# A change to a kernel

A Trainium2 kernel in Tile. Each change is traced through the code before it is run; then its result is given, and at the end why.

## The inputs

The reference program's inputs, by name, type and shape:

~~~text
L0_attn_a_resid: float32 [4, 1024, 256]
L0_attn_a_norm_w: float32 [256]
L0_attn_a_skip_w: float32 [512, 256]
L0_attn_a_in_w: float32 [512, 256]
L0_attn_a_conv_w: float32 [512, 4]
L0_attn_a_conv_b: float32 [512]
L0_attn_a_wd1: float32 [128, 512]
L0_attn_a_wd2: float32 [512, 128]
L0_attn_a_wd2_b: float32 [512]
L0_attn_a_wB: float32 [16, 512]
L0_attn_a_wC: float32 [16, 512]
L0_attn_a_A_log: float32 [512, 16]
L0_attn_a_W_D: float32 [512]
L0_attn_a_out_w: float32 [256, 512]
L0_attn_b_Wq: float32 [256, 256]
L0_attn_b_Wk: float32 [256, 256]
L0_attn_b_Wv: float32 [256, 256]
L0_attn_b_Wu: float32 [256, 256]
L0_attn_b_Wo: float32 [256, 256]
L0_ffn_W_q: float32 [256, 128]
L0_ffn_keys: float32 [2, 64, 64]
L0_ffn_down_embed: float32 [512, 256]
L0_ffn_up_embed: float32 [512, 256]
L0_ffn_gate_w: float32 [256, 1024]
L0_ffn_up_w: float32 [256, 1024]
L0_ffn_down_w: float32 [1024, 256]
~~~

## The kernel

This version passes the check below. Parts that the changes do not touch are left out, as marked.

~~~python
from contextlib import ExitStack
from types import SimpleNamespace
import numpy as np
import concourse.bacc as bacc
import concourse.bass as bass
import concourse.tile as tile
from concourse import mybir
from concourse.bass_utils import run_bass_kernel_spmd
from concourse.masks import make_identity
F32 = mybir.dt.float32
AF = mybir.ActivationFunctionType
ALU = mybir.AluOpType
AX = mybir.AxisListType
PSUM = bass.MemoryType.PSUM
DRAM = bass.MemoryType.DRAM
P = 128
B, L, D = 4, 1024, 256
NT = B * L
KD = D // P
G = 512
NG = NT // G
TG = G // P
E, N, R, KC = 512, 16, 128, 4
EC = E // P
NEXP, NKEY, TOPK, INTER = 512, 64, 8, 1024
XC = NEXP // P
IC = INTER // P
HEADS, DH = 16, 16
EPS = 1e-5
class Pinned:
    def __init__(self, tc, eng):
        self.tc, self.eng = tc, eng
    def __getattr__(self, name):
        f = getattr(self.eng, name)
        def call(*args, **kw):
            return self.tc.keep_in_program_order(f(*args, **kw))
        return call
class Net:
    def __init__(self, ctx, tc, io):
        self.tc, self.nc, self.io = tc, tc.nc, io
        nc = self.nc
        self.const = ctx.enter_context(tc.tile_pool(name="const", bufs=1))
        self.small = ctx.enter_context(tc.tile_pool(name="small", bufs=4))
        self.ident = self.const.tile([P, P], F32, tag="ident", name="ident")
        make_identity(nc, self.ident)
        self.eps = self.const.tile([P, 1], F32, tag="eps", name="eps")
        nc.vector.memset(self.eps, EPS)
        self.mhalf = self.const.tile([P, 1], F32, tag="mhalf", name="mhalf")
        nc.vector.memset(self.mhalf, -0.5)
    def load(self, pool, name, shape, src=None, eng=None):
        t = pool.tile(shape, F32, tag=f"w_{name}", name=f"w_{name}")
        (eng or self.nc.scalar).dma_start(out=t, in_=self.io[name] if src is None else src)
        return t
    def load_rows(self, pool, name, k, m, eng=None):
        src = self.io[name].rearrange("(k p) m -> p k m", p=P)
        return self.load(pool, name, [P, k, m], src, eng)
    def layernorm(self, g, out):
        nc, xg = self.nc, self.x[g]
        st = self.small.tile([P, TG, 6], F32, tag="bnst", name="bnst")
        mv = self.small.tile([P, TG, 2], F32, tag="bnmv", name="bnmv")
# ... lines 61 to 63 left out
        ri = self.small.tile([P, TG], F32, tag="ri", name="ri")
# ... lines 65 to 71 left out
    def transposed(self, pool, src, k):
        ps = pool.tile([P, G], F32, tag="mm", name="tr")
        for t in range(TG):
            self.nc.tensor.transpose(
                ps[:, t * P : (t + 1) * P], src[:, t, k * P : (k + 1) * P], self.ident
            )
        return ps
    def product(self, pool, pairs, m=P, n=G, tag="mm"):
        ps = pool.tile([m, n], F32, tag=tag, name="ps")
        for i, (lhsT, rhs) in enumerate(pairs):
            self.nc.tensor.matmul(
                ps, lhsT=lhsT, rhs=rhs, start=i == 0, stop=i == len(pairs) - 1
            )
        return ps
    def ssm(self, xs, hs, behind):
# ... lines 87 to 90 left out
        with ExitStack() as ctx:
            dram = ctx.enter_context(tc.tile_pool(name="ssm_dram", bufs=2, space=DRAM))
            late = ctx.enter_context(tc.tile_pool(name="ssm_late", bufs=1, side="right"))
            late2 = ctx.enter_context(tc.tile_pool(name="ssm_late2", bufs=2, side="right"))
            late3 = ctx.enter_context(tc.tile_pool(name="ssm_late3", bufs=3, side="right"))
            late4 = ctx.enter_context(tc.tile_pool(name="ssm_late4", bufs=4, side="right"))
            mm = ctx.enter_context(
                tc.tile_pool(name="ssm_mm", bufs=3, space=PSUM, side="right")
            )
            scan = ctx.enter_context(ExitStack())
            wp = scan.enter_context(tc.tile_pool(name="ssm_w", bufs=1))
            one = scan.enter_context(tc.tile_pool(name="ssm_one", bufs=1))
            two = scan.enter_context(tc.tile_pool(name="ssm_two", bufs=2))
            hp = scan.enter_context(tc.tile_pool(name="ssm_h", bufs=2, space=PSUM))
            ap = scan.enter_context(tc.tile_pool(name="ssm_a", bufs=3, space=PSUM))
            xw, gates, norms, bcds = {}, {}, {}, {}
            ended, gated_all, stored = {-2, -1}, {-2, -1}, set()
            def load_x(g):
                xw[g] = late4.tile([P, TG, D], F32, tag="x", name="xw")
                if g:
                    sp.dma_start(out=xw[g], in_=xv[g])
                else:
                    for t in range(TG):
                        sp.dma_start(out=xw[g][:, t, :], in_=xv[g][:, t, :])
            def weights(name):
                t = one.tile([P, KD, E], F32, tag="w4", name=name)
                sp.dma_start(out=t, in_=io[name].rearrange("(k p) m -> p k m", p=P))
                return t
            load_x(0)
            in_w0 = weights("in_wT")
            skip_w0 = late.tile([P, IC, G], F32, tag="av", name="skip_w0")[:, :KD, :]
            sp.dma_start(out=skip_w0, in_=io["skip_wT"].rearrange("(k p) m -> p k m", p=P))
            load_x(1)
            conv_w = self.load(wp, "conv_w", [P, EC, KC])
# ... lines 125 to 130 left out
            a_log = self.load(wp, "A_log", [P, EC, N])
            w_d_col = self.load(wp, "W_D", [P, EC])
            out_w = self.load_rows(late, "out_wT", EC, D)
            down_w = self.load_rows(late, "down_w", IC, D)
            a_neg = wp.tile([P, EC, N], F32, tag="a_neg", name="a_neg")
            state = wp.tile([P, EC, N], F32, tag="state", name="state")
            carry = wp.tile([P, EC, KC - 1], F32, tag="carry", name="carry")
            def rsqrt(out, v):
                pool.tensor_scalar(out, v, EPS, None, ALU.add)
                pool.tensor_tensor(out, out, self.mhalf.to_broadcast(list(out.shape)), ALU.pow)
            def moments(g):
                mv = late2.tile([P, TG, 2], F32, tag="mv", name="mv")
                for t in range(TG):
                    st = late2.tile([P, 6], F32, tag="st", name="st")
                    dve.bn_stats(st, xw[g][:, t, :])
                    dve.bn_aggr(mv[:, t, :], st)
                return mv
            def shift(s, mean, name):
                b = late2.tile([P, TG], F32, tag=name, name=name)
                pool.tensor_tensor(b, mean, s, ALU.mult)
                pool.tensor_scalar(b, b, -1.0, None, ALU.mult)
                return b
            def statistics(g):
                mv = moments(g)
                mean, var = mv[:, :, 0], mv[:, :, 1]
                yield
                s1 = late4.tile([P, TG], F32, tag="s1", name="s1")
                s2 = late4.tile([P, TG], F32, tag="s2", name="s2")
                rsqrt(s1, var)
                yield
                pool.tensor_tensor(s2, s1, s1, ALU.mult)
                pool.tensor_tensor(s2, s2, var, ALU.mult)
                rsqrt(s2, s2)
                yield
                pool.tensor_tensor(s2, s2, s1, ALU.mult)
                b1, b2 = shift(s1, mean, f"b1{g % 2}"), shift(s2, mean, f"b2{g % 2}")
                pool.tensor_scalar(s1, s1, 1.0, None, ALU.add)
                norms[g] = s1, b1, s2, b2
                yield
            def mul(ps, pairs, first=True, last=True):
                for i, (lhsT, rhs) in enumerate(pairs):
                    pe.matmul(
                        ps, lhsT=lhsT, rhs=rhs, start=first and i == 0,
                        stop=last and i == len(pairs) - 1,
                    )
            def bank(shape, name):
                return mm.tile(shape, F32, tag="mm", name=name)
            def silu_gate(g):
                act.activation(gates[g], gates[g], AF.Silu)
            def turn(src, k):
                ps = bank([P, G], "tr")
                for t in range(TG):
                    pe.transpose(
                        ps[:, t * P : (t + 1) * P], src[:, t, k * P : (k + 1) * P], self.ident
                    )
                return ps
            def normalised(g, out, s, b, ts=range(TG)):
                for t in ts:
                    st, bt = s[:, t : t + 1], b[:, t : t + 1]
                    act.activation(
                        out[:, t, :], xw[g][:, t, :], AF.Identity, scale=st, bias=bt
                    )
            def evac(out, ps, scale=None, bias=None):
                if scale is not None:
                    act.activation(out, ps, AF.Copy, scale=scale)
                elif bias is not None:
                    act.activation(out, ps, AF.Identity, bias=bias)
                else:
                    act.copy(out, ps)
            def begun(xc, t):
                ps = bank([P, E], "xdT")
                for c in range(EC):
                    pe.transpose(
                        ps[:, c * P : (c + 1) * P], xc[:, c, t * P : (t + 1) * P], self.ident
                    )
                return ps
            def prepare(g, got):
# ... lines 208 to 210 left out
                rn = one.tile([P, TG, D], F32, tag="rn", name="rn")
# ... lines 212 to 215 left out
                rnT = one.tile([P, KD, G], F32, tag="rnT", name="rnT")
                evac(rnT[:, 0, :], ps, scale=norm_w[:, 0:1])
                ps = turn(rn, 1)
                xin = one.tile([P, EC, KC - 1 + G], F32, tag="xe", name="xin")
# ... lines 220 to 225 left out
                def w_in(c):
                    ps = bank([P, G], "xin")
                    mul(ps, [(in_w[:, k, c * P : (c + 1) * P], rnT[:, k, :]) for k in range(KD)])
                    return ps
                xc = one.tile([P, EC, G], F32, tag="xc", name="xc")
                begun_taps = []
                def convolve(c, ps):
                    evac(xin[:, c, KC - 1 :], ps)
                    act.activation(
                        xc[:, c, :], ps, AF.Identity, scale=conv_w[:, c, KC - 1 :],
                        bias=conv_b[:, c : c + 1],
                    )
                    begun_taps.extend((c, k) for k in range(KC - 1))
                def tap():
                    c, k = begun_taps.pop(0)
                    part, by = xin[:, c, k : k + G], conv_w[:, c, k : k + 1]
                    t = two.tile([P, G], F32, tag="tap", name="tap")
                    act.activation(t, part, AF.Copy, scale=by)
                    pool.tensor_tensor(xc[:, c, :], xc[:, c, :], t, ALU.add)
# ... lines 245 to 264 left out
                gate = late2.tile([P, EC, G], F32, tag="gate", name="gate")
                def w_skip(c):
                    ps = bank([P, G], "skip")
                    cs = slice(c * P, (c + 1) * P)
                    mul(ps, [(skip_w[:, k, cs], rnT[:, k, :]) for k in range(KD)])
                    return ps
# ... lines 271 to 286 left out
                dt1 = one.tile([P, G], F32, tag="db", name="dt1")
# ... lines 288 to 290 left out
                def z(c):
                    ps = bank([P, G], "z")
                    mul(ps, [(wd2[:, c * P : (c + 1) * P], dt1)])
                    return ps
                delta = two.tile([P, EC, G], F32, tag="delta", name="delta")
                dx = two.tile([P, EC, G], F32, tag="dx", name="dx")
                def step_sizes(c, ps):
                    evac(delta[:, c, :], ps, bias=wd2_b[:, c : c + 1])
                def by_x(c):
                    pool.tensor_tensor(dx[:, c, :], delta[:, c, :], xc[:, c, :], ALU.mult)
                def by_w_d(c):
                    evac(xc[:, c, :], xc[:, c, :], scale=w_d_col[:, c : c + 1])
                yield 1.8, 0.6
                bc = one.tile([P, EC, KC - 1 + G], F32, tag="xe", name="bc")[: 2 * N, 0, :G]
                evac(bc, ps)
                bcd = dram.tile([N, G], F32, tag="bcd", name="bcd")
# ... lines 307 to 321 left out
                cT = late2.tile([P, TG, N], F32, tag="cT", name="cT")
# ... lines 323 to 332 left out
                acc = late2.tile([P, TG, E], F32, tag="acc", name="acc")
# ... lines 334 to 345 left out
            def finish(g, acc):
                gate, xg = gates[g], xw[g]
                def turned(t):
                    ps = bank([P, EC, P], "yT")
                    for c in range(EC):
                        pe.transpose(ps[:, c, :], acc[:, t, c * P : (c + 1) * P], self.ident)
                    return ps
                yield 0.5, 0
                ps = turned(0)
                for t in range(TG):
# ... lines 356 to 358 left out
                    y = late.tile([P, EC, P], F32, tag="y", name="y")
# ... lines 360 to 371 left out
            def ask_w():
                i = asked_w[0]
                if i < NG * 2 * IC:
                    name = "gate_w" if i // IC % 2 == 0 else "up_w"
                    w = late3.tile([P, KD, P], F32, tag="gu", name=name)
                    src = io[name].rearrange("(k p) (c m) -> c p k m", p=P, m=P)
                    sp.dma_start(out=w, in_=src[i % IC])
                    ahead_w.append(w)
                    asked_w[0] += 1
            def norm(g, got):
                yield 0, 0, 0, True
                mv = moments(g)
                ri = late2.tile([P, TG], F32, tag="ri", name="ri")
# ... lines 385 to 390 left out
                if g < NG - 1:
                    ln = one.tile([P, TG, D], F32, tag="rn", name="ln")
                else:
                    ln = late4.tile([P, TG, D], F32, tag="x", name="ln")
# ... lines 395 to 398 left out
                hT = late2.tile([P, KD, G], F32, tag="hT", name="hT")
# ... lines 400 to 407 left out
            def mlp(g, hT):
                xg = xw[g]
                ups = {}
                def raised(c, ps):
                    while ups:
                        by_up(min(ups))
                    if room[0] >= 0.8:
                        ups[c] = late2.tile([P, G], F32, tag="up", name="up_v")
                        act.activation(ups[c], ps, AF.Copy, scale=0.5)
                        room[0] -= 1
                    else:
                        dve.scalar_tensor_tensor(
                            av[:, c, :], ps, 0.5, av[:, c, :], ALU.mult, ALU.mult
                        )
                def by_up(c):
                    pool.tensor_tensor(av[:, c, :], av[:, c, :], ups.pop(c), ALU.mult)
                def silu(c, ps):
                    t = late2.tile([P, G], F32, tag="up", name="tanh")
                    act.activation(t, ps, AF.Tanh, scale=0.5)
                    dve.scalar_tensor_tensor(av[:, c, :], t, 1.0, ps, ALU.add, ALU.mult)
                yield 0, 0
                av = late.tile([P, IC, G], F32, tag="av", name="av")
# ... lines 430 to 472 left out
            class Queue:
                def __init__(self):
                    self.all, self.cost = [], None
                def add(self, it):
                    self.all.append(it)
                def next_cost(self):
                    while self.cost is None and self.all:
                        self.cost = next(self.all[0], None)
                        if self.cost is None:
                            self.all.pop(0)
                    return self.cost
                def stage(self):
                    if self.next_cost() is not None:
                        self.cost = next(self.all[0], None)
                        if self.cost is None:
                            self.all.pop(0)
                def fits(self, pe_us, act_us):
                    c = self.next_cost()
                    return c is not None and c[0] <= pe_us and c[1] <= act_us
            prep, ends, mlps = Queue(), Queue(), Queue()
            def end(g):
                yield from finish(g, data[g][3])
                got = []
                yield from norm(g, got)
                mlps.add(mlp(g, *got))
            LONG, RATE, MOST = 4.0, 3.2, 4.6
            left, free, room, since, waited = [0.0], [0.0], [0.0], [9], [0]
            def tick(ahead):
                left[0] = min(left[0] + RATE, MOST)
                free[0], lump = min(free[0] + 2.7, 4.0), False
                room[0] = min(room[0] + 1.3, 1.9)
                light = all((q.next_cost() or (0, 0))[0] < 1 for q in (prep, ends))
                held = False
                for q, must in ((prep, True), (ends, False), (mlps, False), (mlps, False)):
                    c = q.next_cost()
                    if c is None or q is mlps and held:
                        continue
                    long = c[1] > LONG
                    if long and not must:
                        after = prep.next_cost()
                        if lump or since[0] < 2 or after is not None and after[1] > LONG:
                            continue
                    if len(c) > 3 and not lump and waited[0] < 2:
                        waited[0] += 1
                        continue
                    fits = c[0] <= left[0] and (c[1] <= max(free[0], 0.6) or long and free[0] > 1.0)
                    fits = fits and (len(c) < 3 or c[2] <= room[0])
                    held = held or q is ends and (c[0] > left[0] or c[0] > 0.5 and since[0] < 0)
                    if must or fits:
                        if long:
                            ahead()
                            lump, since[0] = True, -1
                        if len(c) > 3:
                            waited[0] = 0
                        q.stage()
                        left[0] -= c[0]
                        free[0] -= c[1]
                        room[0] -= c[2] if len(c) > 2 else 0
                        after = mlps.next_cost()
                        if q is mlps and (not light or c == (0, 0) or after and after[1]):
                            break
                since[0] += 1
            data = {}
            def first_group():
                mhalf = self.mhalf.to_broadcast([P, TG])
                mv = moments(0)
                mean, var = mv[:, :, 0], mv[:, :, 1]
                s1, s2 = (late4.tile([P, TG], F32, tag=n, name=n) for n in ("s1", "s2"))
                b1, b2 = (late2.tile([P, TG], F32, tag=f"{n}0", name=n) for n in ("b1", "b2"))
                dve.tensor_scalar(s1, var, EPS, None, ALU.add)
                pool.tensor_tensor(s1, s1, mhalf, ALU.pow)
                dve.tensor_tensor(s2, s1, s1, ALU.mult)
                dve.tensor_tensor(s2, s2, var, ALU.mult)
                dve.tensor_scalar(s2, s2, EPS, None, ALU.add)
                pool.tensor_tensor(s2, s2, mhalf, ALU.pow)
                dve.tensor_tensor(s2, s2, s1, ALU.mult)
                dve.scalar_tensor_tensor(b2, mean, -1.0, s2, ALU.mult, ALU.mult)
                rn = one.tile([P, TG, D], F32, tag="rn", name="rn")
                turned = [bank([P, G], "tr") for _ in range(KD)]
                for t in range(TG):
                    st, bt = s2[:, t : t + 1], b2[:, t : t + 1]
                    dve.tensor_scalar(rn[:, t, :], xw[0][:, t, :], st, bt, ALU.mult, ALU.add)
                    for k in range(KD):
                        pe.transpose(
                            turned[k][:, t * P : (t + 1) * P], rn[:, t, k * P : (k + 1) * P],
                            self.ident,
                        )
                rnT = one.tile([P, KD, G], F32, tag="rnT", name="rnT")
                dve.tensor_scalar(rnT[:, 0, :], turned[0], norm_w[:, 0:1], None, ALU.mult)
                evac(rnT[:, 1, :], turned[1], scale=norm_w[:, 1:2])
                act.activation(a_neg, a_log, AF.Exp)
                act.activation(a_neg, a_neg, AF.Copy, scale=-1.0)
                xin = one.tile([P, EC, KC - 1 + G], F32, tag="xe", name="xin")
                pool.memset(xin[:, :, : KC - 1], 0.0)
                xc = one.tile([P, EC, G], F32, tag="xc", name="xc")
                gate = late2.tile([P, EC, G], F32, tag="gate", name="gate")
                def raise_by(ps, w, c):
                    cs = slice(c * P, (c + 1) * P)
                    mul(ps, [(w[:, k, cs], rnT[:, k, :]) for k in range(KD)])
                    return ps
                def w_in(c):
                    if c < 3:
                        ps = bank([P, G], "xin")
                    else:
                        ps = hp.tile([P, G], F32, tag="hT", name="xin")
                    return raise_by(ps, in_w0, c)
                def w_skip(c):
                    if c:
                        ps = ap.tile([P, G], F32, tag="a", name="skip")
                    else:
                        ps = hp.tile([P, G], F32, tag="hT", name="skip")
                    return raise_by(ps, skip_w0, c)
                def taken(c, ps):
                    act.copy(xin[:, c, KC - 1 :], ps)
                    act.activation(
                        xc[:, c, :], ps, AF.Identity, scale=conv_w[:, c, KC - 1 :],
                        bias=conv_b[:, c : c + 1],
                    )
                    for k in range(KC - 1):
                        dve.scalar_tensor_tensor(
                            xc[:, c, :], xin[:, c, k : k + G], conv_w[:, c, k : k + 1],
                            xc[:, c, :], ALU.mult, ALU.add,
                        )
                xins = [w_in(c) for c in range(EC)]
                skips = [w_skip(0), w_skip(1)]
                taken(0, xins[0])
                taken(1, xins[1])
                sums = []
                for c in range(EC):
                    act.activation(xc[:, c, :], xc[:, c, :], AF.Silu)
                    if c + 2 < EC:
                        taken(c + 2, xins[c + 2])
                        skips.append(w_skip(c + 2))
                    if c == 0:
                        sums = bank([P, G], "dt1"), bank([2 * N, G], "bc")
                    at = c == 0, c == EC - 1
                    mul(sums[0], [(wd1[:, c, :], xc[:, c, :])], *at)
                    mul(sums[1], [(wbc[:, c, :], xc[:, c, :])], *at)
                act.copy(carry, xin[:, :, G:])
                numbers = statistics(1)
                next(numbers)
                dt1 = one.tile([P, G], F32, tag="db", name="dt1")
                dve.tensor_copy(dt1, sums[0])
                bc = one.tile([P, EC, KC - 1 + G], F32, tag="xe", name="bc")[: 2 * N, 0, :G]
                act.copy(bc, sums[1])
                bcd = dram.tile([N, G], F32, tag="bcd", name="bcd")
                sp.dma_start(out=bcd, in_=bc[:N, :])
                bcds[0] = bcd
                delta = two.tile([P, EC, G], F32, tag="delta", name="delta")
                dx = two.tile([P, EC, G], F32, tag="dx", name="dx")
                bts[0] = thr.tile([P, G], F32, tag="bt", name="bt")
                for c in range(EC):
                    ps = bank([P, G], "z")
                    mul(ps, [(wd2[:, c * P : (c + 1) * P], dt1)])
                    act.activation(delta[:, c, :], ps, AF.Softplus, bias=wd2_b[:, c : c + 1])
                    if c == 1:
                        b0 = hp.tile([P, G], F32, tag="hT", name="b0")
                        mul(b0, [(ones, bc[:1, :])])
                act.copy(bts[0], b0)
                for c in range(EC):
                    dve.tensor_copy(gate[:, c, :], skips[c])
                for c in range(EC):
                    dve.tensor_tensor(dx[:, c, :], delta[:, c, :], xc[:, c, :], ALU.mult)
                u = four.tile([P, 2, G], F32, tag="u", name="u")
                for c in range(2):
                    dve.tensor_tensor(u[:, c, :], dx[:, c, :], b0, ALU.mult)
                us[0] = u
                ps = bank([P, TG, 2 * N], "bcT")
                for t in range(TG):
                    pe.transpose(
                        ps[:, t, :], bc[:, t * P : (t + 1) * P], self.ident[: 2 * N, : 2 * N]
                    )
                cT = late2.tile([P, TG, N], F32, tag="cT", name="cT")
                acc = late2.tile([P, TG, E], F32, tag="acc", name="acc")
                data[0] = delta, dx, cT, acc
                gates[0] = gate
                times_b(1)
                for c in range(EC):
                    pool.tensor_scalar(
                        xc[:, c, :], xc[:, c, :], w_d_col[:, c : c + 1], None, ALU.mult
                    )
                for k in range(3):
                    decay(k)
                evac(cT, ps[:, :, N:])
                for t in range(TG):
                    evac(acc[:, t, :], begun(xc, t))
                for _ in numbers:
                    pass
                pool.tensor_tensor(b1, mean, s1, ALU.mult)
                pool.tensor_scalar(b1, b1, -1.0, None, ALU.mult)
                pool.tensor_scalar(s1, s1, 1.0, None, ALU.add)
                def shifted():
                    for t in (0, 2):
                        yield 0, 1.0
                        normalised(0, xw[0], s1, b1, (t, t + 1))
                mlps.add(shifted())
            thr = scan.enter_context(tc.tile_pool(name="ssm_thr", bufs=2))
            four = scan.enter_context(tc.tile_pool(name="ssm_four", bufs=4))
            ones = two.tile([P, G], F32, tag="tap", name="ones")[:1, :P]
            pool.memset(ones, 1.0)
            engines = SimpleNamespace(tensor=pe, vector=dve, scalar=act, gpsimd=pool, sync=sp)
            first_h = {}
            us, bts, decays = {}, {}, {}
            def row(s):
                if s < NG * N:
                    n = s % N
                    bts[s] = thr.tile([P, G], F32, tag="bt", name="bt")
                    sp.dma_start(
                        out=bts[s], in_=bcds[s // N][n : n + 1, :].partition_broadcast(P)
                    )
            def times_b(q):
                g, n, half = q // (2 * N), q // 2 % N, q % 2
                if g >= NG:
                    return
                dx = data[g][1]
                if half == 0:
                    row(q // 2 + 1)
                u = four.tile([P, 2, G], F32, tag="u", name="u")
                pool.tensor_tensor(
                    u, dx[:, 2 * half : 2 * half + 2, :],
                    bts[q // 2].unsqueeze(1).to_broadcast([P, 2, G]), ALU.mult,
                )
                us[q] = u
            def decay(k, spare=False):
                s, c = k // EC, k % EC
                if k not in decays and s < NG * N:
                    a = (one if spare else ap).tile([P, G], F32, tag="a", name="a")
                    n = s % N
                    act.activation(
                        a, data[s // N][0][:, c, :], AF.Exp, scale=a_neg[:, c, n : n + 1]
                    )
                    decays[k] = a
            def sum_up(s, h, half):
                g, n = s // N, s % N
                cT, acc = data[g][2:]
                for t in (2 * half, 2 * half + 1):
                    ps = hp.tile([P, E], F32, tag="hT", name="hT")
                    for c in range(EC):
                        pe.transpose(
                            ps[:, c * P : (c + 1) * P], h[:, c, t * P : (t + 1) * P], self.ident
                        )
                    dve.scalar_tensor_tensor(
                        acc[:, t, :], ps, cT[:, t, n : n + 1], acc[:, t, :], ALU.mult, ALU.add
                    )
            AHEAD = 3
# ... lines 718 to 726 left out
            for s in range(NG * N):
# ... lines 728 to 741 left out
                h = two.tile([P, EC, G], F32, tag="h", name="h")
                for half in range(2):
# ... lines 744 to 748 left out
                    for i in range(2):
                        c = 2 * half + i
                        dve.tensor_tensor_scan(
                            h[:, c, :], decays.pop(2 * q + i), u[:, i, :],
                            0.0 if first else state[:, c, n : n + 1], ALU.mult, ALU.add,
                        )
                    if kept_state is not None:
# ... lines 756 to 761 left out
                    if q % (2 * N) >= 27 and g + 2 < NG and g + 2 not in counted:
                        while g + 2 not in xw:
                            mlps.stage()
                        counted.add(g + 2)
                        stats = statistics(g + 2)
                    if next(stats, 0) is None:
                        room[0] -= 1
                    tick(lambda: (decay(2 * q + 2), decay(2 * q + 3, True), decay(2 * q + 4)))
                if g == NG - 1 and n == N // 2 + 1:
                    while g - 1 not in ended:
                        ends.stage()
                    t = late2.tile([P, EC, G], F32, tag="gate", name="asked")
                    for i in range(2):
                        first_h[i * NG // 2] = t[:, i * KD : (i + 1) * KD, :]
                        sp.dma_start(out=first_h[i * NG // 2], in_=hs[i * NG // 2])
                    key_w = late2.tile([P, TG, E], F32, tag="acc", name="key_w")
                if g == NG - 1 and n == N - 4:
                    self.key_weights(engines, self.w, key_w, bank)
                if first:
                    def kept_state(n=n, h=h):
                        act.copy(state[:, :, n : n + 1], h[:, :, G - 1 : G])
                before = h
            route0 = bank([P, 2, 2, 2 * NKEY], "route")
            self.scores(engines, self.w, 0, first_h, route0)
            for half in range(2):
# ... lines 787 to 795 left out
    def attention(self):
        nc, tc = self.nc, self.tc
        with ExitStack() as ctx:
            wp = ctx.enter_context(tc.tile_pool(name="at_w", bufs=1, reuse_waits="tile"))
            two = ctx.enter_context(tc.tile_pool(name="at_two", bufs=2, reuse_waits="tile"))
            mm = ctx.enter_context(tc.tile_pool(name="at_mm", bufs=4, space=PSUM, reuse_waits="tile"))
            kvp = ctx.enter_context(tc.tile_pool(name="at_kv", bufs=1, space=PSUM, reuse_waits="tile"))
            op = ctx.enter_context(tc.tile_pool(name="at_o", bufs=2, space=PSUM, reuse_waits="tile"))
            wq = self.load_rows(wp, "Wq", KD, D)
            wkv = wp.tile([P, KD, 2 * D], F32, tag="wkv", name="wkv")
# ... lines 806 to 812 left out
            mask = wp.tile([P, P // DH, DH], F32, tag="mask", name="mask")
# ... lines 814 to 824 left out
            BT = L // P
            def batch(b):
                groups = (2 * b, 2 * b + 1)
                hT = two.tile([P, KD, L], F32, tag="hT", name="hT")
                for i, g in enumerate(groups):
                    ln = two.tile([P, TG, D], F32, tag="ln", name="ln")
# ... lines 831 to 834 left out
                kv = [
                    kvp.tile([P, P], F32, tag=f"kv{c}", name=f"kv{c}") for c in range(KD)
                ]
                u = two.tile([P, BT, D], F32, tag="u", name="u")
                for t in range(BT):
                    ts = slice(t * P, (t + 1) * P)
                    ps = self.product(mm, [(hT[:, k, ts], wkv[:, k, :]) for k in range(KD)])
                    kk = two.tile([P, D], F32, tag="kk", name="kk")
                    nc.scalar.activation(kk, ps[:, :D], AF.Relu, scale=scale)
                    vv = two.tile([P, D], F32, tag="vv", name="vv")
# ... lines 845 to 854 left out
                qT = two.tile([P, KD, L], F32, tag="qT", name="qT")
# ... lines 856 to 868 left out
                kvb = two.tile([P, KD, P], F32, tag="kvb", name="kvb")
                for c in range(KD):
                    nc.vector.tensor_tensor(kvb[:, c, :], kv[c], mask, ALU.mult)
                o = two.tile([P, BT, D], F32, tag="o", name="o")
                ss = two.tile([P, BT, HEADS], F32, tag="oss", name="oss")
                for t in range(BT):
                    po = op.tile([P, D], F32, tag="o", name="po")
# ... lines 876 to 882 left out
                    sq = two.tile([P, D], F32, tag="sq", name="sq")
# ... lines 884 to 889 left out
                rt = two.tile([P, BT, HEADS], F32, tag="ort", name="ort")
# ... lines 891 to 900 left out
                for i, g in enumerate(groups):
                    oT = two.tile([P, KD, G], F32, tag="oT", name="oT")
# ... lines 903 to 921 left out
    def expert_weights(self, pool):
        nc = self.nc
        self.w = w = {}
        w["W_qT"] = pool.tile([P, D], F32, tag="w_q", name="w_q")
        self.asked = [(w["W_qT"], self.io["W_qT"])]
        w["keys"] = []
        for t in range(2):
            kb = pool.tile([P, 2, NKEY], F32, tag=f"keys{t}", name=f"keys{t}")
# ... lines 930 to 933 left out
        for name, step, n, base in (("steps", 1, TOPK, 0), ("down", -1, NKEY, -1)):
            w[name] = pool.tile([P, n], F32, tag=name, name=name)
# ... lines 936 to 939 left out
        w["below"] = pool.tile([P, TOPK, TOPK], F32, tag="below", name="below")
# ... lines 941 to 945 left out
        return w
    def key_weights(self, nc, w, out, bank):
        w["scores"] = []
        for t in range(2):
            sw = out[:, t, : KD * 2 * NKEY].rearrange("p (k n) -> p k n", k=KD)
            ps = bank([P, KD, 2 * NKEY], "scores")
            for k in range(KD):
                nc.tensor.matmul(
                    ps[:, k, :], lhsT=w["W_qT"][:, k * P : (k + 1) * P], rhs=w["keys"][t],
                    start=True, stop=True,
                )
            nc.scalar.copy(sw, ps)
            w["scores"].append(sw)
    def mlp_weights(self, w, pool):
        w["gate_w"] = self.load_rows(pool, "gate_w", KD, INTER)
        w["up_w"] = self.load_rows(pool, "up_w", KD, INTER)
        w["down_w"] = self.load_rows(pool, "down_w", IC, D)
    def scores(self, nc, w, g, hT, ps):
        for m in range(2):
            mt = 2 * g + m
            col = slice((mt % TG) * P, (mt % TG + 1) * P)
            for t in range(2):
                h = hT[mt // TG + t * NG // 2]
                for k in range(KD):
                    nc.tensor.matmul(
                        ps[:, t, m, :], lhsT=h[:, k, col], rhs=w["scores"][t][:, k, :],
                        start=k == 0, stop=k == KD - 1,
                    )
    def route(self, nc, w, g, hT, pools, got, ps=None):
        one, tables, sm, mm = pools
        M4 = 4
        dve = nc.vector
        if ps is None:
            ps = mm.tile([P, 2, 2, 2 * NKEY], F32, tag="mm", name="route")
            self.scores(nc, w, g, hT, ps)
        yield
        r = sm.tile([P, 2 * M4, NKEY], F32, tag="r", name="r")
        nc.scalar.copy(r, ps.rearrange("p t m (h k) -> p (t m h) k", h=2))
        yield
        v = sm.tile([P, 2 * M4, TOPK], F32, tag="v", name="v")
# ... lines 986 to 988 left out
        d = sm.tile([P, 2 * M4, NKEY + TOPK], F32, tag="d", name="d")
# ... lines 990 to 998 left out
        def over(x, axis):
            return x.unsqueeze(axis).to_broadcast(sh)
        def pairs(name):
            return sm.tile([P, M4, TOPK * TOPK], F32, tag=name, name=name)
        def grid(x):
            return x.rearrange("p m (a b) -> p m a b", a=TOPK)
        def eights(name):
            return sm.tile([P, M4, TOPK], F32, tag=name, name=name)
# ... lines 1007 to 1024 left out
        zi = sm.tile([P, M4], F32, tag="zi", name="zi")
# ... lines 1026 to 1033 left out
        tb = tables.tile([P, M4, NEXP], F32, tag="tb", name="tb")
        tbv = tb.rearrange("p m (i j) -> p m i j", i=TOPK)
        def entries(m):
            for i in range(TOPK):
                nc.scalar.activation(
                    tbv[:, m, i, :], d[:, M4 + m, 0:NKEY], AF.Copy,
                    scale=ex[:, m, i : i + 1],
                )
        yield
        entries(0)
        eq = one.tile([P, M4, NKEY, TOPK], F32, tag="eq", name="eq")
# ... lines 1045 to 1051 left out
        code = sm.tile([P, M4, NKEY], F32, tag="code", name="code")
# ... lines 1053 to 1065 left out
        before = eq.rearrange("p m j b -> p (m j b)")[:, : M4 * TOPK * 2 * TOPK].rearrange(
            "p (m i b) -> p m i b", m=M4, i=TOPK
        )
# ... lines 1069 to 1089 left out
        last = sm.tile([P, M4], F32, tag="last", name="last")
# ... lines 1091 to 1107 left out
    def spread(self, pool, tb, i):
        st = pool.tile([P, XC, P], F32, tag="st", name="st")
        for c in range(XC):
            self.nc.tensor.transpose(st[:, c, :], tb[:, i, c * P : (c + 1) * P], self.ident)
        return st
    def chosen(self, pool, stp, mm, w, h, table):
        nc = self.nc
        wt = pool.tile([P, XC, G], F32, tag="wt", name="wt")
# ... lines 1116 to 1128 left out
    def raise_x(self, pool, g, w, wt, act):
        for t in range(TG):
            ts = slice(t * P, (t + 1) * P)
            ps = self.product(
                pool,
                [(a[:, ts], w["down_w"][:, c, :]) for c, a in enumerate(act)]
                + [(wt[:, c, ts], w["up_emb"][:, c, :]) for c in range(XC)],
                n=D, tag="o",
            )
            self.nc.vector.tensor_tensor(
                self.x[g][:, t, :], self.x[g][:, t, :], ps, ALU.add
            )
    def experts(self, w, xpool, xs, hs, rest):
        tc, nc, ends, mlps, bank = self.tc, rest.engines, rest.ends, rest.mlps, rest.bank
        with ExitStack() as ctx:
            def pool(name, bufs, **kw):
                return ctx.enter_context(
                    tc.tile_pool(name=name, bufs=bufs, reuse_waits="tile", **kw)
                )
# ... lines 1148 to 1154 left out
            key_w = xpool.tile([P, 2, KD, 2 * NKEY], F32, tag="key_w", name="key_w")
# ... lines 1156 to 1161 left out
            def load(into, g):
                while g == NG - 1 and ends.next_cost():
                    ends.stage()
                tag = "hT" if into is hT else f"ask{g // half}"
                into[g] = two.tile([P, KD, G], F32, tag=tag, name=tag)
                nc.sync.dma_start(out=into[g], in_=hs[g])
            def product(ps, pairs):
                for i, (lhsT, rhs) in enumerate(pairs):
                    nc.tensor.matmul(
                        ps, lhsT=lhsT, rhs=rhs, start=i == 0, stop=i == len(pairs) - 1
                    )
            def begin(g):
                tables[g] = []
                ps = None if g else rest.route0
                routes[g] = self.route(nc, w, g, asks, (one, one, one, rp), tables[g], ps)
                next(routes[g])
            def apply(g):
                h = hT.pop(g)
                wt = two.tile([P, XC, G], F32, tag="wt", name="wt")
                def emb(c):
                    ps = bank([P, G], "emb")
                    cs = slice(c * P, (c + 1) * P)
                    product(ps, [(w["down_embT"][:, k, cs], h[:, k, :]) for k in range(KD)])
                    return ps
                def silu(c, ps):
                    nc.scalar.activation(wt[:, c, :], ps, AF.Silu)
# ... lines 1188 to 1201 left out
                def rows(i):
                    st = stp.tile([P, XC, P], F32, tag="st", name="st")
                    for c in range(XC):
                        nc.tensor.transpose(
                            st[:, c, :], tb[:, i, c * P : (c + 1) * P], self.ident
                        )
                    return st
                def weigh(i, st):
                    part = wv[:, :, i // 2, :, i % 2]
                    nc.vector.tensor_tensor(part, part, st, ALU.mult)
# ... lines 1212 to 1220 left out
                def up(t):
                    ps = op.tile([P, D], F32, tag="o", name="o")
                    ts = slice(t * P, (t + 1) * P)
                    product(ps, [(wt[:, c, ts], w["up_emb"][:, c, :]) for c in range(XC)])
                    return ps
                def raised(t, ps):
                    xt = self.x[g][:, t, :]
                    nc.vector.tensor_tensor(xt, xt, ps, ALU.add)
# ... lines 1229 to 1238 left out
            COST = (0.9, 0.9, 1.7, 3.4, 3.4, 2.7, 1.7, 1.7)
            def beside(cost):
                left[0] = min(left[0] + 3.5, 6.0) - cost
                for q in (ends, mlps):
                    c = q.next_cost()
                    if c is not None and c[0] <= left[0]:
                        q.stage()
                        left[0] -= c[0]
# ... lines 1247 to 1252 left out
            for step in range(8 * NG + 6):
                g, k = step // 8, step % 8
                if k == 0 and g < NG:
# ... lines 1256 to 1258 left out
                    self.x[g] = xpool.tile([P, TG, D], F32, tag=f"x{g}", name=f"x{g}")
# ... lines 1260 to 1278 left out
    def ffn(self, w, out):
        nc, tc = self.nc, self.tc
        with ExitStack() as ctx:
            one = ctx.enter_context(tc.tile_pool(name="ff_one", bufs=1, reuse_waits="tile"))
            two = ctx.enter_context(tc.tile_pool(name="ff_two", bufs=2, reuse_waits="tile"))
            sm = ctx.enter_context(tc.tile_pool(name="ff_sm", bufs=2, reuse_waits="tile"))
            acts = ctx.enter_context(tc.tile_pool(name="ff_act", bufs=IC + 2, reuse_waits="tile"))
            mm = ctx.enter_context(tc.tile_pool(name="ff_mm", bufs=4, space=PSUM, reuse_waits="tile"))
            stp = ctx.enter_context(tc.tile_pool(name="ff_st", bufs=2, space=PSUM, reuse_waits="tile"))
            op = ctx.enter_context(tc.tile_pool(name="ff_o", bufs=2, space=PSUM, reuse_waits="tile"))
            hT = [None] * NG
            for g in (0, 4, 1, 5, 2, 6, 3, 7):
                h = one.tile([P, KD, G], F32, tag=f"hT{g}", name=f"hT{g}")
                ln = two.tile([P, TG, D], F32, tag="ln", name="ln")
# ... lines 1293 to 1297 left out
            def route(g):
                got = []
                for _ in self.route(nc, w, g, hT, (one, two, sm, mm), got):
                    pass
                return got[0]
            table = route(0)
            for g in range(NG):
                h = hT[g]
                act = []
                for c in range(IC):
# ... lines 1308 to 1310 left out
                    s = two.tile([P, G], F32, tag="s", name="s")
                    nc.scalar.activation(s, pg, AF.Silu)
                    a = acts.tile([P, G], F32, tag="act", name="act")
# ... lines 1314 to 1320 left out
    def store(self, out, g):
        ov = out.rearrange("(g t p) d -> g p t d", p=P, t=TG)
        self.nc.sync.dma_start(out=ov[g], in_=self.x[g])
def build(nc, io, out):
    with tile.TileContext(nc) as tc, ExitStack() as ctx:
        net = Net(ctx, tc, io)
        kept = ctx.enter_context(tc.tile_pool(name="kept", bufs=1, space=DRAM))
        xs = [kept.tile([P, TG, D], F32, tag=f"xs{g}", name=f"xs{g}") for g in range(NG)]
        hs = [kept.tile([P, KD, G], F32, tag=f"hs{g}", name=f"hs{g}") for g in range(NG)]
        w = net.expert_weights(ctx.enter_context(tc.tile_pool(name="ex_w", bufs=1)))
        def behind(rest):
            xpool = ctx.enter_context(tc.tile_pool(name="x", bufs=1, reuse_waits="tile"))
            net.experts(w, xpool, xs, hs, rest)
        net.ssm(xs, hs, behind)
        net.mlp_weights(
            w, ctx.enter_context(tc.tile_pool(name="ff_w", bufs=1, reuse_waits="tile"))
        )
        net.attention()
        net.ffn(w, out)
def layouts(v):
    a, f = "L0_attn_a_", "L0_ffn_"
    def cols(x):
        return x.reshape(-1, P, *x.shape[1:]).swapaxes(0, 1)
# ... lines 1344 to 1368 left out
def kernel(**inputs):
    arrays = layouts({k: np.asarray(v) for k, v in inputs.items()})
    nc = bacc.Bacc("TRN2", target_bir_lowering=False, num_devices=1)
    io = {
        k: nc.dram_tensor(f"in_{k}", x.shape, mybir.dt.from_np(x.dtype), kind="ExternalInput").ap()
        for k, x in arrays.items()
    }
    out = nc.dram_tensor("out_x", (NT, D), F32, kind="ExternalOutput").ap()
    build(nc, io, out)
    r = run_bass_kernel_spmd(nc, [{f"in_{k}": x for k, x in arrays.items()}], core_ids=[0])
    return r.results[0]["out_x"].reshape(B, L, D)
~~~

## The check

Each version is built for the chip and then run in the instruction-level simulator with its race detector on. The run must end, and the outputs must be finite and agree with the reference within bounds. A version can fail by a data race, a semaphore race, a deadlock, NaN or inf, wrong values, a read of memory that it has not written, or a refusal by the build. The simulator fills memory that was never written with NaN and refuses most reads of bytes that still belong to an earlier tile. Tile gives a tile its slot at its first write; tiles of one tag take their slots in the order in which the code first writes them, while other ready work may be reordered; a deadlock over slots is found when the kernel is built.

## Change 1, to the kernel above

~~~diff
--- before.py
+++ after.py
@@ -118,7 +118,8 @@
                 return t
             load_x(0)
             in_w0 = weights("in_wT")
-            skip_w0 = late.tile([P, IC, G], F32, tag="av", name="skip_w0")[:, :KD, :]
+            spare = late.tile([P, IC, G], F32, tag="av", name="skip_w0")
+            skip_w0 = spare[:, :KD, :]
             sp.dma_start(out=skip_w0, in_=io["skip_wT"].rearrange("(k p) m -> p k m", p=P))
             load_x(1)
             conv_w = self.load(wp, "conv_w", [P, EC, KC])
@@ -532,8 +533,11 @@
                         if q is mlps and (not light or c == (0, 0) or after and after[1]):
                             break
                 since[0] += 1
-            data = {}
+            data, starts = {}, []
             def first_group():
+                cold = hp.tile([P, E], F32, tag="hT", name="cold")
+                for i in range(48):
+                    pe.transpose(cold[:, :P], self.ident, self.ident)
                 mhalf = self.mhalf.to_broadcast([P, TG])
                 mv = moments(0)
                 mean, var = mv[:, :, 0], mv[:, :, 1]
@@ -557,7 +561,7 @@
                             turned[k][:, t * P : (t + 1) * P], rn[:, t, k * P : (k + 1) * P],
                             self.ident,
                         )
-                rnT = one.tile([P, KD, G], F32, tag="rnT", name="rnT")
+                rnT = spare[:, KD : 2 * KD, :]
                 dve.tensor_scalar(rnT[:, 0, :], turned[0], norm_w[:, 0:1], None, ALU.mult)
                 evac(rnT[:, 1, :], turned[1], scale=norm_w[:, 1:2])
                 act.activation(a_neg, a_log, AF.Exp)
@@ -576,12 +580,6 @@
                     else:
                         ps = hp.tile([P, G], F32, tag="hT", name="xin")
                     return raise_by(ps, in_w0, c)
-                def w_skip(c):
-                    if c:
-                        ps = ap.tile([P, G], F32, tag="a", name="skip")
-                    else:
-                        ps = hp.tile([P, G], F32, tag="hT", name="skip")
-                    return raise_by(ps, skip_w0, c)
                 def taken(c, ps):
                     act.copy(xin[:, c, KC - 1 :], ps)
                     act.activation(
@@ -594,7 +592,6 @@
                             xc[:, c, :], ALU.mult, ALU.add,
                         )
                 xins = [w_in(c) for c in range(EC)]
-                skips = [w_skip(0), w_skip(1)]
                 taken(0, xins[0])
                 taken(1, xins[1])
                 sums = []
@@ -602,19 +599,21 @@
                     act.activation(xc[:, c, :], xc[:, c, :], AF.Silu)
                     if c + 2 < EC:
                         taken(c + 2, xins[c + 2])
-                        skips.append(w_skip(c + 2))
                     if c == 0:
                         sums = bank([P, G], "dt1"), bank([2 * N, G], "bc")
                     at = c == 0, c == EC - 1
                     mul(sums[0], [(wd1[:, c, :], xc[:, c, :])], *at)
                     mul(sums[1], [(wbc[:, c, :], xc[:, c, :])], *at)
                 act.copy(carry, xin[:, :, G:])
-                numbers = statistics(1)
-                next(numbers)
+                for _ in statistics(1):
+                    pass
+                pool.tensor_tensor(b1, mean, s1, ALU.mult)
+                pool.tensor_scalar(b1, b1, -1.0, None, ALU.mult)
+                pool.tensor_scalar(s1, s1, 1.0, None, ALU.add)
                 dt1 = one.tile([P, G], F32, tag="db", name="dt1")
                 dve.tensor_copy(dt1, sums[0])
                 bc = one.tile([P, EC, KC - 1 + G], F32, tag="xe", name="bc")[: 2 * N, 0, :G]
-                act.copy(bc, sums[1])
+                dve.tensor_copy(bc, sums[1])
                 bcd = dram.tile([N, G], F32, tag="bcd", name="bcd")
                 sp.dma_start(out=bcd, in_=bc[:N, :])
                 bcds[0] = bcd
@@ -628,10 +627,9 @@
                     if c == 1:
                         b0 = hp.tile([P, G], F32, tag="hT", name="b0")
                         mul(b0, [(ones, bc[:1, :])])
-                act.copy(bts[0], b0)
                 for c in range(EC):
-                    dve.tensor_copy(gate[:, c, :], skips[c])
-                for c in range(EC):
+                    if c == 2:
+                        dve.tensor_copy(bts[0], b0)
                     dve.tensor_tensor(dx[:, c, :], delta[:, c, :], xc[:, c, :], ALU.mult)
                 u = four.tile([P, 2, G], F32, tag="u", name="u")
                 for c in range(2):
@@ -647,25 +645,33 @@
                 data[0] = delta, dx, cT, acc
                 gates[0] = gate
                 times_b(1)
-                for c in range(EC):
+                for c in (0, 1):
                     pool.tensor_scalar(
                         xc[:, c, :], xc[:, c, :], w_d_col[:, c : c + 1], None, ALU.mult
                     )
-                for k in range(3):
-                    decay(k)
-                evac(cT, ps[:, :, N:])
-                for t in range(TG):
-                    evac(acc[:, t, :], begun(xc, t))
-                for _ in numbers:
-                    pass
-                pool.tensor_tensor(b1, mean, s1, ALU.mult)
-                pool.tensor_scalar(b1, b1, -1.0, None, ALU.mult)
-                pool.tensor_scalar(s1, s1, 1.0, None, ALU.add)
-                def shifted():
+                def rest():
                     for t in (0, 2):
                         yield 0, 1.0
                         normalised(0, xw[0], s1, b1, (t, t + 1))
-                mlps.add(shifted())
+                    for c in range(EC + 1):
+                        yield (1.7 if c < EC else 0), (0.6 if c else 0)
+                        if c:
+                            evac(gate[:, c - 1, :], skip)
+                        if c < EC:
+                            skip = raise_by(bank([P, G], "skip"), skip_w0, c)
+                def start(q):
+                    decay(2 * q + 2)
+                    decay(2 * q + 3)
+                    if q == 0:
+                        evac(cT, ps[:, :, N:])
+                        for c in (2, 3):
+                            evac(xc[:, c, :], xc[:, c, :], scale=w_d_col[:, c : c + 1])
+                        return
+                    pair = [(t, begun(xc, t)) for t in (2 * q - 2, 2 * q - 1)]
+                    for t, p in pair:
+                        evac(acc[:, t, :], p)
+                starts.append(start)
+                mlps.add(rest())
             thr = scan.enter_context(tc.tile_pool(name="ssm_thr", bufs=2))
             four = scan.enter_context(tc.tile_pool(name="ssm_four", bufs=4))
             ones = two.tile([P, G], F32, tag="tap", name="ones")[:1, :P]
@@ -766,7 +772,14 @@
                         stats = statistics(g + 2)
                     if next(stats, 0) is None:
                         room[0] -= 1
-                    tick(lambda: (decay(2 * q + 2), decay(2 * q + 3, True), decay(2 * q + 4)))
+                    if q < 3:
+                        starts[0](q)
+                    if q == 4:
+                        prep.stage()
+                    if q:
+                        tick(
+                            lambda: (decay(2 * q + 2), decay(2 * q + 3, True), decay(2 * q + 4))
+                        )
                 if g == NG - 1 and n == N // 2 + 1:
                     while g - 1 not in ended:
                         ends.stage()
~~~

### Trace

1. The diff, hunk by hunk.
 - `late` tag "av": the whole tile gets the name `spare`; `skip_w0` stays its planes 0:2.
 - `starts = []` is added. `first_group` opens with `cold`, an `hp` tile (tag "hT"), and 48 transposes into its first 128 columns.
 - `rnT` becomes `spare[:, 2:4, :]` in place of a `one` tile.
 - `w_skip`, the list `skips` and their uses of `hp` and `ap` go.
 - `statistics(1)` is drained at once, and the three Pool ops on `b1` and `s1` move up.
 - `bc` and `bts[0]` are now copied by `dve`. The copies `gate <- skips` go.
 - Scaling of `xc` by `w_d_col` stays on Pool for c 0, 1 and moves to ScalarE in `start(0)` for c 2, 3.
 - `decay(0..2)`, the `cT` copy and the `acc` fill leave `first_group`. `start(q)` takes the last two over.
 - `rest()` joins `mlps`: the two normalisations, then four skip products and their copies to `gate`.
 - In the loop, `starts[0](q)` runs for q 0 to 2, q = 0 has no tick, and q = 4 has an extra `prep.stage()`.

2. `spare`. IC = 8 planes exist, so 2:4 is in bounds. The DMA writes 0:2. `dve.tensor_scalar(rnT[:, 0, :], ...)` and `evac(rnT[:, 1, :], ...)` write planes 2 and 3 before `w_in` reads them. Does another "av" tile take the slot before the last skip product? The printed "av" tile is `mlp`'s, reached only through `mlps`. That queue is FIFO: `rest()` is added in `first_group`, `mlp(g, *got)` only when `end(g)` finishes. All four `raise_by` calls precede `mlp(0)`, so its slot wait points backwards.

3. PSUM capacity: `mm` 3, `hp` 2, `ap` 3 make 8 banks, with no new pool. `cold` is [P, 512] fp32, 2048 bytes, one bank. `hp` order is now `cold`, `xin` for c = 3, then `b0`. `b0` takes `cold`'s slot, whose only accessors are transposes earlier on the same PE queue. Nothing reads `cold`, and each fp32 transpose has a [128, 128] input and identity, so nothing unwritten is consumed.

4. `mm` banks in `first_group`. xin 0, 1, 2 take three; `sums` takes two as `taken` frees them; z takes the rest. z for c = 1 or 2 needs `sums` evacuated, by `dve.tensor_copy(dt1, sums[0])` and the new `dve.tensor_copy(bc, sums[1])`. Can the latter block? `bc` has tag "xe", so it needs `xin` released; `act.copy(carry, xin[:, :, G:])` is issued earlier and waits for ScalarE writes of `xin` only. No cycle. VectorE reading PSUM and writing fp32 SBUF is legal.

5. `bts[0]`. The DVE copy stands in the `dx` loop at c == 2, after `mul(b0, ...)` was emitted in the z loop. Its reader, `times_b(1)` on Pool, comes later in the code and reads SBUF, never `b0`. The products `u` read `b0` on the same engine as the copy. The accesses are ordered.

6. Statistics. Draining the generator writes `norms[1]` from `xw[1]`, loaded by `load_x(1)`. `b1` and `s1` are finished by Pool before `rest` reads them; `mean` and `s1` were written above. The removed `for _ in numbers` loses nothing.

7. Decays. The first scan pops 0 and 1, yet `start(0)` makes only 2 and 3. Who makes 0 and 1? `tick`'s `ahead` fires only beside a long stage, so ordinary iterations must get decays from lines 718 to 726, 728 to 741 or 744 to 748, which are left out. The guard `if k not in decays` suits a general call there, but that cannot be confirmed. On slots: `ap` has three, 0 and 1 are held, 2 takes the third, and 3 waits for scan 0, already issued on DVE and not dependent on later ScalarE work.

8. `start`, by hand. q = 0: `evac(cT, ps[:, :, N:])`; `ps` is still the "bcT" bank, since `rest` and `start` bind no `ps` of `first_group`. Then xc planes 2 and 3 are scaled in place, after `dx` read them. q = 1: t = 0, 1, two banks, both evacuated to `acc`. q = 2: t = 2, 3. When does `sum_up` first read `acc`? It needs a finished `h`; with `before` from s = 0, half 0 of s = 1 is q = 2 and reads t = 0, 1, written at q = 1; half 1 is q = 3 and reads t = 2, 3, written at q = 2. The call line is left out, but this fits. Reading `cT` follows q = 0.

9. Can banks or `xc` lock up? At q = 2 `start(2)` precedes the tick, so only the tick of q = 1 lies between. It runs one `prep` stage and at most two of `mlps`. Two stages of `rest` are both normalisations, so no skip bank is held. `prep` may hold one, and the pair needs two: three exactly. `xc` of group 1 is first written in `convolve`; one stage, starting with `rn`, its turn and `rnT`, seems too few to get there, though the yields are partly left out. Skip products later hold one bank at a time: `evac` of the previous comes before `bank` of the next.

10. `gate` of group 0. Formerly filled in `first_group`, it is now filled over seven `mlps` stages. Could `silu_gate(0)` or `finish(0)` read first? `silu_gate` reads `gates[0]` in full, and its call is left out. If it stands in group 1's Silu lump, that comes after statistics, turns, four `w_in` products and 12 taps, one stage per tick. `rest` costs 1.0 of ScalarE twice and 1.7 of PE four times against refills of 2.7 and 3.2. Seven stages within roughly ten ticks looks feasible, with two tries per tick; it is not proved. `finish(0)` comes in group 1's time, after 31 ticks.

11. Loop glue. `prep.stage()` at q = 4 makes up for the tick dropped at q = 0, so `prepare` has as many stages in the group. `gates[0]` is written late, but "gate" has two slots, for groups 0 and 1.

12. Weighing. No printed line gives a fault. The riskiest new access is the read of `gate` of group 0; what orders it is the queue pace in `tick`, backed for the slot by FIFO `mlps`. The most likely failure would be a read of unwritten `gate`, then a lock over `mm` banks. The makers of `decay(0)` and `decay(1)` are unseen. The forecast is a pass, with doubt from the unseen call of `silu_gate`.

Verdict before the run: it passes the check (chance of passing: 66 in 100).

### Result

The version passed the check. It also gave the right result on a Trainium2 chip.

## Why change 1 passed

A near version deadlocked:

~~~text
DeadlockException: Deadlock detected!
Tile u_564 (needed by I-565, InstTensorTensor from kernel.py::36) is waiting for a slot of tag 'u' (without tag= or offset=, a tile's tag is its name) of pool 'ssm_four' (bufs=4); all of that tag's slots are held by u_431, u_459, u_501, u_532.
Tile rnT_517 (needed by I-518, InstActivation from kernel.py::36) is waiting for a slot of tag 'rnT' (without tag= or offset=, a tile's tag is its name) of pool 'ssm_one' (bufs=1); all of that tag's slots are held by rnT_268.
[cut]
~~~

From that version to this one:

~~~diff
--- before.py
+++ after.py
@@ -119,5 +119,6 @@
             load_x(0)
             in_w0 = weights("in_wT")
-            skip_w0 = late.tile([P, IC, G], F32, tag="av", name="skip_w0")[:, :KD, :]
+            spare = late.tile([P, IC, G], F32, tag="av", name="skip_w0")
+            skip_w0 = spare[:, :KD, :]
             sp.dma_start(out=skip_w0, in_=io["skip_wT"].rearrange("(k p) m -> p k m", p=P))
             load_x(1)
@@ -561,5 +562,5 @@
                             self.ident,
                         )
-                rnT = one.tile([P, KD, G], F32, tag="rnT", name="rnT")
+                rnT = spare[:, KD : 2 * KD, :]
                 dve.tensor_scalar(rnT[:, 0, :], turned[0], norm_w[:, 0:1], None, ALU.mult)
                 evac(rnT[:, 1, :], turned[1], scale=norm_w[:, 1:2])
~~~

The easiest place to break is the life of group 0's `rnT`. Change 1 moves its last readers, the four products `raise_by(bank([P, G], "skip"), skip_w0, c)`, from `first_group` into `rest()`, which runs from `mlps` beside `prepare` of group 1. `prepare` writes its own `rnT`, from the pool `one`, which has one slot for that tag.

The near version kept group 0's `rnT` there too. Its message has an activation, I-518, waiting for tag `rnT`, held by `rnT_268`: likely `evac(rnT[:, 0, :], ps, scale=norm_w[:, 0:1])` of group 1 against group 0's tile. The engines are evidently pinned (`keep_in_program_order`), so the `evac` into `gate` and the decays written after it could not pass I-518; the wait for `u` likely follows.

Here `rnT = spare[:, KD : 2 * KD, :]` leaves that slot to group 1. The next printed taker of tag `av` is `mlp`. `mlps.add(rest())` comes before any `mlps.add(mlp(g, *got))` and the queue is first in, first out, so that slot wait points backwards. In the earlier kernel the skip products were written inside `first_group`, before group 1's `rnT`. The rule, from code and message: a one-slot tile's readers must not be made to wait for its next taker, as they are when they, or the evacuations that free the banks they need, are queued behind it on an engine kept in program order.

The trace in hindsight. The forecast was right. Step 2 decided it by closing the `av` slot through the queue order, but no step asked why `rnT` left `one`, and step 12 ranked `gate` as the riskiest access instead.

Step 10 is false in "with two tries per tick": `after and after[1]` breaks the loop after stages 1, 3, 4, 5 and 6 of `rest`, whose next costs are 1.0, 0.6, 0.6, 0.6 and 0.6; only stage 2, followed by `(1.7, 0)`, can allow a second try in that tick.

Steps 7, 8, 9 and 10 rested partly on left-out lines. The pass settles for the check the makers of `decay(0)` and `decay(1)`, the `mm` banks, and `gate` being written in time; the chip gave the right result too.

To carry over. When a tile's readers are moved into a later work queue, check who next takes its one-slot tag, and whether those readers still come before that taker on the engines kept in program order.
